# A change to a kernel

A Trainium2 kernel in Tile for eight cores. Each change is traced through the code before it is run; then its result is given, and at the end why.

## The inputs

From the reference program:

~~~python
kernel_name = 'mk_adj_preln_d1_adj_r2_5f6166'
_drawn_inputs = setup_float32
def setup_float32(seed: int=0):
    np.random.seed(seed)
    _w = jnp.asarray
    def _rec_inputs():
        import jax
        import jax.numpy as jnp
        _gk = jax.random.key(0)
        x = 7.22e-05 + 1 * jax.random.normal(jax.random.fold_in(_gk, 1), (64, 128, 1024), jnp.float32)
        _a = jax.random.bernoulli(jax.random.fold_in(_gk, 2), 0.03125, (128, 128))
        _a = jnp.logical_or(_a, jnp.swapaxes(_a, -1, -2))
        _a = jnp.logical_or(_a, jnp.eye(128, dtype=bool))
        _af = _a.astype(jnp.float32)
        _af = _af * jax.random.uniform(jax.random.fold_in(_gk, 3), (128, 128), jnp.float32, 0.05, 0.27663)
        adj = _af
        return (x, adj)
    x, adj = _rec_inputs()
    def _L0_gnn_setup():
        import jax, jax.numpy as jnp
        import numpy as np
        N, B, T = (1024, 16, 128)
        key = jax.random.key(0)
        k1, k2, k3, k4 = jax.random.split(key, 4)
        x = jax.random.normal(k1, (B, T, N), dtype=jnp.float32)
        weight = jax.random.normal(k2, (T, T), dtype=jnp.float32) * (1.0 / np.sqrt(T))
        bias = jax.random.normal(k3, (T,), dtype=jnp.float32) * 0.01
        u = jax.random.uniform(k4, (N * N, 2), dtype=jnp.float32, minval=1e-06, maxval=1.0 - 1e-06)
        gumbel = -jnp.log(-jnp.log(u))
        return {'x': x, 'weight': weight, 'bias': bias, 'gumbel': gumbel}
    _L0_gnn_all = _L0_gnn_setup()
    _L0_gnn_in = {k: v for k, v in _L0_gnn_all.items() if k in ('bias', 'gumbel')}
    del _L0_gnn_all
    return {'x': x, 'adj': adj, 'L0_gnn_bias': _L0_gnn_in['bias'], 'L0_gnn_gumbel': _L0_gnn_in['gumbel']}
def setup_float32(seed=0):
    import zlib
    import numpy as np
    out = dict(_drawn_inputs(seed))
    spreads = {}
    factors = {'L0_gnn_bias': 6.683, 'L0_gnn_gumbel': 5.902}
    for name, (base, spread) in spreads.items():
        noise = np.random.default_rng([zlib.crc32(name.encode()), seed]).standard_normal(out[name].shape)
        drawn = base * np.exp(spread * noise) if base else spread * noise
        out[name] = jnp.asarray(drawn.astype(out[name].dtype))
    for name, factor in factors.items():
        out[name] = (out[name] * factor).astype(out[name].dtype)
    return out
def setup_inputs():
    return {k: jnp.asarray(v).astype(jnp.bfloat16) for k, v in setup_float32(0).items()}
~~~

## The kernel

This version passes the check below.

~~~python
from concourse import mybir
import concourse.bass as bass
from concourse.libnrt import PhysicalAddress, logical_to_physical_core_id, get_dma_mask_from_physical
G = [list(range(8))]
BF = mybir.dt.bfloat16
F32 = mybir.dt.float32
U8 = mybir.dt.uint8
U16 = mybir.dt.uint16
ALU = mybir.AluOpType
ACT = mybir.ActivationFunctionType
NB = 8
def input_shard_spec():
    return {"x": (("core_a", "core_b", "hbm"), None, None)}
def peers(arm):
    rank = arm.logical % 8
    base = arm.logical - rank
    out = []
    for r in range(8):
        pa = PhysicalAddress.from_phys(logical_to_physical_core_id(base + r))
        out.append((pa.pnc, pa.rid, get_dma_mask_from_physical(arm.pa.phys, pa.phys)))
    return rank, out
def kernel(tc, ins, outs):
    nc = tc.nc
    x, wt, bias, gum = ins["x"], ins["adj"], ins["L0_gnn_bias"], ins["L0_gnn_gumbel"]
    out = outs[0]
    Pool = mybir.EngineType.Pool
    SP = mybir.EngineType.SP
    V, S, T, P = nc.vector, nc.scalar, nc.tensor, nc.gpsimd
    with tc.sbuf_pool(name="sbuf", bufs=1) as pool, tc.psum_pool(name="ps", bufs=7) as pp:
        def bank():
            return pp.tile([128, 512], F32, name="bank")
        def tl(shape, dt, name):
            return pool.tile(shape, dt, name=name)
        xs = tl([128, NB, 1024], BF, "xs")
        u = tl([128, NB, 1024], BF, "u")
        xw = tl([128, 8, NB, 128], BF, "xw")
        recv = tl([128, 7, NB, 1024], BF, "recv")
        slot = lambda i, a, b: recv[:, i, a:b, :].rearrange("p a b -> p (a b)")
        gc = slot(0, 2, 4).rearrange("p (k q j c) -> p k q j c", k=8, q=4, c=2)
        gr = slot(0, 4, 6)
        gp = slot(0, 6, 8).rearrange("p (c k d) -> p c k d", c=2, k=8)
        junk, junk2 = slot(1, 2, 3), slot(1, 4, 5)
        dg = slot(1, 3, 4).rearrange("p (b t) -> p b t", b=NB)
        nm8 = [slot(5, 2 + c, 3 + c).bitcast(U8).rearrange("p (r d k) -> p r d k", r=8, k=2) for c in range(4)]
        nmu = [slot(5, 2 + c, 3 + c).bitcast(U16) for c in range(4)]
        nmb = [slot(6, 2 + k, 3 + k) for k in range(6)] + [slot(4, 2 + k, 3 + k) for k in range(2)]
        rv = recv[:].rearrange("p r b n -> p r (b n)").rearrange("p r (q b n) -> p r q b n", q=4, b=NB)
        a2a = tl([128, 8, 128], BF, "a2a")
        hs = slot(1, 5, 6).rearrange("p (k d) -> p k d", k=8)
        xnt = tl([128, 128], BF, "xnt")
        xno = tl([128, 128], BF, "xno")
        xna = tl([128, 8, 128], BF, "xna")
        nmo = tl([128, 8, 128], BF, "nmo")
        nmo8 = tl([128, 4, 128, 2], U8, "nmo8")
        adjo = tl([128, 8, 128], BF, "adjo")
        ngd = tl([128, 8, 128], F32, "ngd")
        ngs = tl([128, 8, 128], F32, "ngs")
        qt = ngd[:].rearrange("p k d -> p (k d)").rearrange("p (a b) -> p a b", a=2)
        sqf = ngs[:].rearrange("p k d -> p (k d)")[:, 0:512].bitcast(BF).rearrange("p (k d) -> p k d", k=8)
        wsd = tl([128, 4, 8, 32], BF, "wsd")
        wa = [tl([128, 8, 8, 32], BF, f"wa{q}") for q in range(4)]
        drw = [tl([128, 8, 32], F32, f"drw{q}") for q in range(4)]
        dgt = tl([128, 4, 8, 32], BF, "dgt")
        dgq = [dgt[:, q] for q in range(4)]
        degc = tl([128, 1], F32, "degc")
        dcol1 = tl([128, 1], F32, "dcol1")
        rn0 = tl([128, 1], F32, "rn0")
        simb = slot(2, 6, 8).bitcast(F32).rearrange("p (k d) -> p k d", k=8)
        xraw = tl([128, 128], BF, "xraw")
        rcol = tl([128, 8, 1], F32, "rcol")
        dcol = tl([128, 8, 1], F32, "dcol")
        idb = tl([128, 128], BF, "idb")
        idn = tl([128, 128], BF, "idn")
        idf = tl([128, 128], F32, "idf")[:]
        onesb = tl([128, 128], BF, "onesb")
        ebig = tl([128, 128], BF, "ebig")
        wsb = tl([128, 128], BF, "wsb")
        wb = tl([128, NB, 128], BF, "wb")
        bsb = tl([128, 1], F32, "bsb")
        bsbb = tl([128, 1], BF, "bsbb")
        st = tl([128, NB, 2, 6], F32, "st")
        mv = tl([128, NB, 2], F32, "mv")
        rstd = tl([128, NB], F32, "rstd")
        asum = tl([128, NB], F32, "asum")
        nm32 = tl([128, NB], F32, "nm32")
        nmean = tl([128, NB], F32, "nmean")
        epst = tl([128, 1], F32, "epst")
        sq = slot(2, 2, 3).bitcast(F32)[:, 0:128]
        rn = tl([128, 1], F32, "rn")
        dmask = tl([128, 1], F32, "dmask")
        sqs = slot(3, 4, 5).bitcast(F32)[:, 0:128]
        fl = lambda t, a, b: t[:, a:b, :].rearrange("p k d -> p (k d)")
        pid = nc.sync.partition_id()
        pida = S.partition_id()
        pidp = P.partition_id()
        xv = x.rearrange("b t n -> t b n")
        gcp = gum.rearrange("(q k j z m) c -> q j k z (m c)", q=4, k=8, j=32, z=4)
        gvr = gum.rearrange("(i j) c -> i (j c)", j=1024)
        pieces = [(0, b, b + 1) for b in range(4)] + [(0, 4, 6), (0, 6, 8)] + [(1, b, b + 2) for b in (0, 2, 4, 6)] + [(2, 0, 2), (2, 2, 4), (2, 4, 8), (3, 0, 4), (3, 4, 8)]
        ONE = 10
        semi = lambda i, g: 2 * i + g if i < ONE else ONE + i
        res = u[:].rearrange("p b n -> p (b n)").rearrange("p (q b n) -> p q b n", q=4, b=NB)
        ov = out.rearrange("(r b) t n -> t r b n", r=8)
        def view(t, q, a, b):
            return t[:, q, a:b, :]
        def exchange(cc, send, get, first=(), hooks={}, base=10):
            for arm in tc.SwitchCoreId([Pool], n=128):
                rank, ps = peers(arm)
                p = ps[0]
                if rank == 0:
                    for f in first:
                        f()
                for i in (send if rank != 0 else get):
                    pc = pieces[i]
                    q, a, b = pc
                    step = min(b - a, 2)
                    if rank != 0:
                        for a0 in range(a, b, step):
                            part = (q, a0, a0 + step)
                            cc.remote_dma(view(rv[:, rank - 1], *part), view(res, *part), remote_sem=cc.sems[base + semi(i, rank // 4)], pid=p[0], routing_id=p[1], dma_engine_mask=p[2])
                        if i in hooks:
                            hooks[i]()
                    else:
                        for g, rs, inc in ((0, range(1, 4), 48), (1, range(4, 8), 32)) if i < ONE else ((0, range(1, 8), 80),):
                            cc.wait_inc(cc.sems[base + semi(i, g)], inc * ((b - a) // step), acquire=[view(rv[:, r - 1], *pc) for r in rs])
        def write(regs, eng):
            def one(r, q, a, b):
                eng.dma_start(out=ov[:, r, a:b, 256 * q:256 * q + 256], in_=view(rv[:, r - 1] if r else res, q, a, b))
            for arm in tc.Switch(regs, 8):
                if arm == 0:
                    one(0, *pieces[0])
                    one(0, *pieces[1])
                    for i, (q, a, b) in enumerate(pieces):
                        if i > 1:
                            one(0, q, a, b)
                        for r, e in ((1, 4), (4, 8)):
                            for a0 in range(a, b):
                                eng.dma_start(out=ov[:, r:e, a0, 256 * q:256 * q + 256], in_=rv[:, r - 1:e - 1, q, a0, :])
        def evac(q, a, n, ps):
            pin = ps[:, 0:256 * n].rearrange("p (b n) -> p b n", b=n)
            xo = xs[:, a:a + n, 256 * q:256 * q + 256]
            tt = qt[:, (a // 2) % 2, 256 * (a % 2):256 * (a % 2) + 256 * n].rearrange("p (b n) -> p b n", b=n)
            for i in range(n):
                V.tensor_tensor(out=tt[:, i, :].rearrange("p (r j) -> p r j", r=8), in0=pin[:, i, :].rearrange("p (r j) -> p r j", r=8), in1=drw[q][:], op=ALU.mult)
            pin = tt
            V.scalar_tensor_tensor(out=res[:, q, a:a + n, :], in0=pin, scalar=bsb[:, 0:1], in1=xo, op0=ALU.add, op1=ALU.add)
        def main(q, a, n):
            ps = bank()
            for i in range(n):
                for k in range(8):
                    T.matmul(ps[:, 256 * i:256 * i + 256], lhsT=xw[:, k, a + i, :], rhs=wa[q][:, :, k, :], start=i == 0 and k == 0, stop=i == n - 1 and k == 7, skip_group_check=True)
            return ps
        wps = pp.tile([128, 512], F32, name="warm", bufs=1)
        def warm(n):
            for i in range(n):
                T.matmul(wps[:], lhsT=idb[:], rhs=xs[:, 0, 0:512], start=True, stop=True)
        with tc.manual_schedule(), tc.collective(replica_groups=G, shared_outs=[recv[:], a2a[:], xna[:], dcol[:], rcol[:]] + [w[:] for w in wa], sems=10 + ONE + len(pieces)) as cc:
            def bcast(dst, src, i, pat="R p f -> S p R f", **kw):
                return cc.remote_dma_broadcast_einops(dst, src, remote_sem=cc.sems[i], **(kw or dict(repeat=pat)))
            for b in range(NB):
                nc.sync.dma_start(out=xs[:, b, :], in_=xv[:, b, :])
                if b == 1:
                    nc.sync.dma_start(out=wsb[:], in_=wt[:, :])
            for q in range(4):
                nc.sync.dma_start(out=gr[32 * q:32 * q + 32, :], in_=gvr[bass.ds(pid * 32 + q * 256, 32), :])
            for q2 in range(4):
                for q in range(4):
                    nc.sync.dma_start(out=gc[32 * q2:32 * q2 + 32, :, q, :, :].rearrange("p k j c -> p k (j c)"), in_=gcp[q2][:, :, q, bass.ds(pid * 64, 64)])
            nc.sync.dma_start(out=bsbb[:], in_=bias.rearrange("(t o) -> t o", o=1))
            def diag(t, v, base):
                P.memset(t, base)
                P.affine_select(out=t, in_=t, compare_op=ALU.not_equal, fill=v, base=0, pattern=[[-1, 128]], channel_multiplier=1)
            diag(idb[:], 1.0, 0.0)
            diag(idn[:], -1.0, 0.0)
            diag(idf, 1.0, 0.0)
            diag(ebig[:], 1e30, 0.0)
            P.memset(onesb[:], 1.0)
            V.memset(epst[:], 1e-5)
            S.activation(out=rstd[:, 0:1], in_=epst[:], func=ACT.Sqrt)
            hps = [(bank(), 0, 512), (bank(), 512, 256), (bank(), 768, 256)]
            col = lambda t, b: t[:, b:b + 1]
            mean = {}
            def dve_sum(b):
                V.tensor_scalar(out=junk2, in0=xs[:, b, :], scalar1=1.0, scalar2=0.0, op0=ALU.mult, op1=ALU.add, accum_out=col(asum, b))
                V.tensor_scalar(out=col(nm32, b), in0=col(asum, b), scalar1=-1.0 / 32768, scalar2=None, op0=ALU.mult)
                V.tensor_scalar(out=col(nmean, b), in0=col(asum, b), scalar1=-1.0 / 1024, scalar2=None, op0=ALU.mult)
                mean[b] = (col(nmean, b), ALU.add)
            def act_sum(b):
                S.activation(out=junk, in_=xs[:, b, :], func=ACT.Identity, accum_out=col(asum, b))
                P.tensor_scalar(out=col(nm32, b), in0=col(asum, b), scalar1=-1.0 / 32768, scalar2=None, op0=ALU.mult)
                P.tensor_scalar(out=col(nmean, b), in0=col(asum, b), scalar1=-1.0 / 1024, scalar2=None, op0=ALU.mult)
                mean[b] = (col(nmean, b), ALU.add)
            def act_sq(b):
                S.activation(out=junk, in_=xs[:, b, :], func=ACT.Square, scale=1.0 / 32, bias=col(nm32, b), accum_out=mv[:, b, 1:2])
            def bns(b, h):
                V.bn_stats(out=st[:, b, h, :], in_=xs[:, b, 512 * h:512 * h + 512])
            def agg(b):
                V.bn_aggr(out=mv[:, b, :], in_=st[:, b, :, :])
                mean[b] = (mv[:, b, 0:1], ALU.subtract)
            def act_std(a, b):
                S.activation(out=rstd[:, a:b], in_=mv[:, a:b, 1], func=ACT.Sqrt, bias=epst[:])
            def mku(b):
                m, op0 = mean[b]
                V.tensor_scalar(out=u[:, b, :].rearrange("p (r q j) -> p r q j", r=8, q=4), in0=xs[:, b, :].rearrange("p (q r j) -> p r q j", q=4, r=8),
                                scalar1=m, scalar2=0.0, op0=op0, op1=ALU.max)
            def rec(a, b):
                V.reciprocal(out=rstd[:, a:b], in_=rstd[:, a:b])
            def mkdg(b, e):
                e.tensor_scalar(out=dg[:, b, :], in0=idb[:], scalar1=col(rstd, b), scalar2=None, op0=ALU.mult)
            def mkwb(b, e):
                e.tensor_scalar(out=wb[:, b, :], in0=wsb[:], scalar1=col(rstd, b), scalar2=None, op0=ALU.mult)
            def hmm(*bs):
                for hp, o, n in hps:
                    for b in bs:
                        T.matmul(hp[:, 0:n], lhsT=dg[:, b, :], rhs=u[:, b, o:o + n], start=b == 0, stop=b == NB - 1)
            xwps = {}
            def xwmm(b, h):
                ps = xwps.get((b, h)) or bank()
                xwps[b, h] = ps
                for i in range(4):
                    k = 4 * h + i
                    T.matmul(ps[:, 128 * i:128 * i + 128], lhsT=u[:, b, 128 * k:128 * k + 128], rhs=wb[:, b, :], start=i == 0, stop=i == 3)
            def xwev(b, h):
                S.copy(xw[:, 4 * h:4 * h + 4, b, :], xwps[b, h][:].rearrange("p (k o) -> p k o", k=4))
            grv = gr.rearrange("p (q r j c) -> p c q r j", q=4, r=8, c=2)
            def gcopy(c, q):
                P.tensor_copy(gp[:, c, :, 32 * q:32 * q + 32], grv[:, c, q, :, :])
            dve_sum(0)
            act_sq(0)
            bns(1, 0)
            mku(0)
            bns(1, 1)
            agg(1)
            act_sum(2)
            act_std(0, 2)
            act_sum(4)
            act_sq(2)
            bns(3, 0)
            mku(1)
            bns(3, 1)
            rec(0, 2)
            mkdg(0, P)
            mkdg(1, P)
            mkwb(0, P)
            agg(3)
            mku(2)
            act_std(2, 4)
            act_sum(6)
            act_sq(4)
            bns(5, 0)
            mku(3)
            bns(5, 1)
            rec(2, 4)
            mkdg(2, P)
            mkdg(3, P)
            gcopy(0, 0)
            agg(5)
            mku(4)
            act_std(4, 6)
            act_sq(6)
            bns(7, 0)
            mku(5)
            bns(7, 1)
            rec(4, 6)
            agg(7)
            mkdg(4, V)
            mkdg(5, P)
            for q in range(1, 4):
                gcopy(0, q)
            mku(6)
            act_std(6, 8)
            mku(7)
            rec(6, 8)
            mkdg(6, V)
            mkdg(7, V)
            hmm(0)
            hmm(1)
            xwmm(0, 0)
            xwmm(0, 1)
            hmm(2)
            hmm(3)
            hmm(4)
            hmm(5)
            hmm(6, 7)
            for q in range(4):
                S.copy(gp[:, 1, :, 32 * q:32 * q + 32], grv[:, 1, q, :, :])
            P.tensor_tensor(out=gp[:, 1, bass.ds(pidp, 1), :], in0=gp[:, 1, bass.ds(pidp, 1), :], in1=ebig[:].unsqueeze(1), op=ALU.subtract)
            mkwb(1, P)
            gps = [bank(), bank()]
            def gmm(h, a, b):
                for i in range(a, b):
                    o = gps[h][:, 128 * i:128 * i + 128]
                    T.matmul(o, lhsT=gp[:, 1, 4 * h + i, :], rhs=idb[:], start=i == 0, stop=False, skip_group_check=True)
                    T.matmul(o, lhsT=gp[:, 0, 4 * h + i, :], rhs=idn[:], start=False, stop=i == 3, skip_group_check=True)
            def gmin(a, b):
                V.tensor_tensor(out=fl(ngs, a, b), in0=gps[a // 4][:, 128 * (a % 4):128 * (a % 4) + 128 * (b - a)], in1=fl(ngd, a, b), op=ALU.min)
            gmm(0, 0, 4)
            gmm(1, 0, 4)
            xwmm(1, 0)
            V.tensor_copy(fl(hs, 0, 4), hps[0][0][:])
            S.copy(fl(hs, 4, 6), hps[1][0][:, 0:256])
            S.copy(fl(hs, 6, 8), hps[2][0][:, 0:256])
            inc = bcast(a2a[:], hs, 0, rearrange="R p S f -> S p R f")
            cc.wait_inc(cc.sems[0], inc, acquire=[a2a[:]])
            for b in range(2, 8):
                mkwb(b, V)
            for a in (0, 4):
                V.tensor_tensor(out=ngd[:, a:a + 4, :].rearrange("p k (q j) -> p k q j", q=4), in0=gc[:, a:a + 4, :, :, 1], in1=gc[:, a:a + 4, :, :, 0], op=ALU.subtract)
            gmin(0, 2)
            xwev(0, 0)
            xwev(0, 1)
            xwev(1, 0)
            sp = bank()
            for r in range(8):
                T.matmul(sp[:, 0:128], lhsT=a2a[:, r, :], rhs=idb[:], start=r == 0, stop=r == 7)
            raw = bank()
            for r in range(8):
                T.matmul(raw[:, 0:128], lhsT=idb[:], rhs=a2a[:, r, :], start=r == 0, stop=r == 7)
            S.activation(out=sq, in_=sp[:, 0:128], func=ACT.Square, accum_out=rn[:])
            S.activation(out=rn0[:], in_=rn[:], func=ACT.Sqrt)
            S.copy(xraw[:], raw[:, 0:128])
            inc = bcast(xna[:], xraw[:], 1)
            V.tensor_scalar(out=rn[:], in0=rn0[:], scalar1=6.4e-11, scalar2=None, op0=ALU.max)
            V.reciprocal(out=rn[:], in_=rn[:])
            V.tensor_scalar(out=xnt[:], in0=sp[:, 0:128], scalar1=rn[:], scalar2=None, op0=ALU.mult)
            gmin(2, 4)
            incr = bcast(rcol[:], rn[:], 1)
            npz = bank()
            T.matmul(npz[:, 0:128], lhsT=xnt[:], rhs=idb[:], start=True, stop=True)
            S.copy(xno[:], npz[:, 0:128])
            gmin(4, 8)
            cc.wait_inc(cc.sems[1], inc + incr, acquire=[xna[:], rcol[:]])
            xwmm(1, 1)
            xwev(1, 1)
            T.matmul(wps[:, 0:256], lhsT=idb[:], rhs=xs[:, 0, 0:256], start=True, stop=True)
            xwps[2, 0] = bank()
            sims = [bank(), bank(), bank()]
            grp = {k: (sims[0], k) if k < 1 else (sims[1], k - 1) if k < 4 else (sims[2], k - 4) for k in range(8)}
            simk = lambda k: grp[k][0][:, 128 * grp[k][1]:128 * grp[k][1] + 128]
            for k in range(8):
                T.matmul(simk(k), lhsT=xna[:, k, :], rhs=xno[:], start=k in (0, 1, 4), stop=k in (0, 3, 7))
            for c in range(4):
                for k in (2 * c, 2 * c + 1):
                    V.scalar_tensor_tensor(out=nmo8[:, c, :, k % 2], in0=simk(k), scalar=rcol[:, k, :], in1=ngs[:, k, :], op0=ALU.mult, op1=ALU.is_gt)
                inc = bcast(nm8[c].rearrange("p r d k -> p r (d k)"), nmo8[:, c].rearrange("p d k -> p (d k)"), 2 + c)
                P.tensor_copy(nmo[:, 2 * c:2 * c + 2, :], nmo8[:, c].rearrange("p d k -> p k d"))
                for k in ((0,), (1, 2, 3), (), (4, 5, 6, 7))[c]:
                    S.activation(out=simb[:, k, :], in_=simk(k), func=ACT.Copy, scale=rcol[:, k, :])
                if c < 3:
                    bh = ((2, 0), (2, 1), (3, 0))[c]
                    xwmm(*bh)
                    if c < 2:
                        xwev(*bh)
                    else:
                        warm(1)
            for c in range(4):
                cc.wait_inc(cc.sems[2 + c], inc, acquire=[nm8[c]])
            def mkadj(a, b):
                V.tensor_tensor(out=fl(adjo, a, b), in0=fl(simb, a, b), in1=fl(ngd, a, b), op=ALU.is_gt)
            def vlo(c):
                V.tensor_scalar(out=nmb[2 * c].bitcast(U16), in0=nmu[c], scalar1=1, scalar2=14, op0=ALU.bitwise_and, op1=ALU.logical_shift_left)
            def vhi(c):
                V.tensor_scalar(out=nmb[2 * c + 1].bitcast(U16), in0=nmu[c], scalar1=6, scalar2=0x4000, op0=ALU.logical_shift_left, op1=ALU.bitwise_and)
            def shi(c):
                S.activation(out=nmb[2 * c + 1].rearrange("p (r d) -> p r d", r=8), in_=nm8[c][:, :, :, 1], func=ACT.Copy, scale=2.0)
            for h in range(2):
                V.tensor_scalar(out=nmb[0].bitcast(U16)[:, 512 * h:512 * h + 512], in0=nmu[0][:, 512 * h:512 * h + 512], scalar1=1, scalar2=14, op0=ALU.bitwise_and, op1=ALU.logical_shift_left)
            for h in range(2):
                V.tensor_scalar(out=nmb[1].bitcast(U16)[:, 512 * h:512 * h + 512], in0=nmu[0][:, 512 * h:512 * h + 512], scalar1=6, scalar2=0x4000, op0=ALU.logical_shift_left, op1=ALU.bitwise_and)
            vlo(1)
            vhi(1)
            vlo(2)
            vhi(2)
            vlo(3)
            vhi(3)
            mkadj(0, 4)
            mkadj(4, 8)
            xwev(3, 0)
            cps = [bank(), bank()]
            for k, m in [(k, m) for k in range(4) for m in range(8)] + [(k, m) for g in (4, 6) for h in range(2) for k in (g, g + 1) for m in range(4 * h, 4 * h + 4)]:
                T.matmul(cps[m // 4][:, 128 * (m % 4):128 * (m % 4) + 128], lhsT=nmb[k][:, 128 * m:128 * m + 128], rhs=nmo[:, k, :],
                         start=k == 0 and m % 4 == 0, stop=k == 7 and m % 4 == 3, skip_group_check=True)
            def ps4(h, a, b):
                return cps[h][:].rearrange("p (m d) -> p m d", m=4)[:, :, a:b]
            wv = lambda q, n, k: wsd[:, q:q + n, k:k + 4, :].rearrange("p q k j -> p k q j")
            dv = lambda t, a, b: t[:, :, a:b].rearrange("p k (q j) -> p k q j", j=32)
            def wsq(h, q, n):
                a, b = 32 * q, 32 * (q + n)
                S.activation(out=sqf[:, 4 * h:4 * h + 4, a:b], in_=ps4(h, a, b), func=ACT.Square)
            def wmul(h, q, n):
                a, b = 32 * q, 32 * (q + n)
                V.tensor_tensor(out=wv(q, n, 4 * h), in0=dv(sqf[:, 4 * h:4 * h + 4], a, b), in1=dv(adjo[:, 4 * h:4 * h + 4], a, b), op=ALU.mult)
            def wsend(q, a=0, b=8):
                return bcast(wa[q][:, :, a:b, :].rearrange("p r k j -> p r (k j)"), wsd[:, q, a:b, :].rearrange("p k j -> p (k j)"), 7 + min(q, 2))
            wsq(0, 0, 1)
            wsq(0, 1, 3)
            wsq(1, 0, 1)
            wsq(1, 1, 3)
            wmul(0, 0, 1)
            wmul(1, 0, 1)
            incq = wsend(0)
            wmul(0, 1, 3)
            wmul(1, 1, 3)
            for b, h in ((3, 1), (4, 0), (4, 1), (5, 0)):
                xwmm(b, h)
            xwev(3, 1)
            xwev(4, 0)
            dre = bank()
            for h in range(2):
                for q in range(4):
                    for k in range(4 * h, 4 * h + 4):
                        T.matmul(dre[32 * q:32 * q + 32, 0:1], lhsT=wsd[:, q, k, :], rhs=onesb[:, 0:1], start=k == 0, stop=k == 7, skip_group_check=True, tile_position=(0, 32 * q))
            V.tensor_scalar(out=degc[:], in0=dre[:, 0:1], scalar1=4.0, scalar2=None, op0=ALU.max)
            V.tensor_scalar(out=dmask[:], in0=dre[:, 0:1], scalar1=6.0, scalar2=None, op0=ALU.is_gt)
            V.reciprocal(out=degc[:], in_=degc[:])
            S.activation(out=dcol1[:], in_=degc[:], func=ACT.Sqrt, scale=dmask[:])
            inc = bcast(dcol[:], dcol1[:], 6)
            wsend(1)
            wsend(2, 0, 6)
            xwev(4, 1)
            xwmm(5, 1)
            xwmm(6, 0)
            xwmm(6, 1)
            V.tensor_copy(bsb[:], bsbb[:])
            cc.wait_inc(cc.sems[6], inc, acquire=[dcol[:]])
            for q in range(4):
                P.tensor_tensor(out=dgq[q], in0=idf[:, 32 * q:32 * q + 32].unsqueeze(1).broadcast_to([128, 8, 32]), in1=dcol[:].broadcast_to([128, 8, 32]), op=ALU.mult)
            def drow(q):
                ps = bank()
                T.matmul(ps[:, 0:256], lhsT=onesb[:], rhs=dgq[q].rearrange("p k j -> p (k j)"), start=True, stop=True)
                S.copy(drw[q][:].rearrange("p k j -> p (k j)"), ps[:, 0:256])
            cc.wait_inc(cc.sems[7], incq, acquire=[wa[0][:]])
            cc.wait_inc(cc.sems[8], incq, acquire=[wa[1][:]])
            def wscale(q, ks, e):
                for k in ks:
                    if e is S:
                        S.activation(out=wa[q][:, :, k, :], in_=wa[q][:, :, k, :], func=ACT.Copy, scale=dcol[:, k, :])
                    else:
                        V.tensor_scalar(out=wa[q][:, :, k, :], in0=wa[q][:, :, k, :], scalar1=dcol[:, k, :], scalar2=None, op0=ALU.mult)
            wscale(0, (0, 1, 2, 4, 5, 6), V)
            wscale(0, (3, 7), S)
            pb = [bank(), bank()]
            def mm0(b, ks):
                for k in ks:
                    T.matmul(pb[b][:, 0:256], lhsT=xw[:, k, b, :], rhs=wa[0][:, :, k, :], start=k == 0, stop=k == (6, 7)[b], skip_group_check=True)
            mm0(0, (0, 3, 1))
            drow(0)
            mm0(0, (2, 7, 4, 5, 6))
            mm0(1, range(8))
            xwev(5, 0)
            xwev(5, 1)
            xwev(6, 0)
            xwev(6, 1)
            evac(0, 0, 1, pb[0])
            evac(0, 1, 1, pb[1])
            wscale(1, range(4), S)
            evac(0, 2, 1, main(0, 2, 1))
            evac(0, 3, 1, main(0, 3, 1))
            wscale(1, range(4, 6), V)
            for b in (4, 5):
                evac(0, b, 1, main(0, b, 1))
            xwmm(7, 0)
            xwmm(7, 1)
            xwev(7, 0)
            xwev(7, 1)
            wscale(1, range(6, 8), V)
            for b in (6, 7):
                evac(0, b, 1, main(0, b, 1))
            for q in range(1, 4):
                drow(q)
            w3 = lambda: (wsend(2, 6, 8), wsend(3))
            exchange(cc, range(6), (), (w3,), {5: w3})
            exchange(cc, (), range(6))
            cc.wait_inc(cc.sems[9], 3 * incq, acquire=[wa[2][:], wa[3][:]])
            for q in range(1, 4):
                for a in range(0, 8, 2):
                    evac(q, a, 2, main(q, a, 2))
                    if q < 3 and a < 4:
                        wscale(q + 1, range(2 * a, 2 * a + 4), V)
            exchange(cc, range(6, len(pieces)), range(6, len(pieces)))
        with tc.manual_schedule():
            write({SP: pid}, nc.sync)
~~~

## The check

Each version is built for the chip and then run in the instruction-level simulator with its race detector on. The run must end, and the outputs must be finite and agree with the reference within bounds. A version can fail by a data race, a semaphore race, a deadlock, NaN or inf, wrong values, a read of memory that it has not written, or a refusal by the build. The simulator fills memory that was never written with NaN and refuses most reads of bytes that still belong to an earlier tile. Tile gives a tile its slot at its first write; tiles of one tag take their slots in the order in which the code first writes them, while other ready work may be reordered; a deadlock over slots is found when the kernel is built.

## Change 1, to the kernel above

~~~diff
--- before.py
+++ after.py
@@ -96,8 +96,8 @@
         xv = x.rearrange("b t n -> t b n")
         gcp = gum.rearrange("(q k j z m) c -> q j k z (m c)", q=4, k=8, j=32, z=4)
         gvr = gum.rearrange("(i j) c -> i (j c)", j=1024)
-        pieces = [(0, b, b + 1) for b in range(4)] + [(0, 4, 6), (0, 6, 8)] + [(1, b, b + 2) for b in (0, 2, 4, 6)] + [(2, 0, 2), (2, 2, 4), (2, 4, 8), (3, 0, 4), (3, 4, 8)]
-        ONE = 10
+        pieces = [(0, b, b + 1) for b in range(4)] + [(0, 4, 5), (0, 5, 6), (0, 6, 7), (0, 7, 8)] + [(1, b, b + 2) for b in (0, 2, 4, 6)] + [(2, 0, 2), (2, 2, 4), (2, 4, 8), (3, 0, 4), (3, 4, 8)]
+        ONE = 12
         semi = lambda i, g: 2 * i + g if i < ONE else ONE + i
         res = u[:].rearrange("p b n -> p (b n)").rearrange("p (q b n) -> p q b n", q=4, b=NB)
         ov = out.rearrange("(r b) t n -> t r b n", r=8)
@@ -469,7 +469,7 @@
             for q in range(1, 4):
                 drow(q)
             w3 = lambda: (wsend(2, 6, 8), wsend(3))
-            exchange(cc, range(6), (), (w3,), {5: w3})
+            exchange(cc, range(8), (), (w3,), {7: w3})
             exchange(cc, (), range(6))
             cc.wait_inc(cc.sems[9], 3 * incq, acquire=[wa[2][:], wa[3][:]])
             for q in range(1, 4):
@@ -477,6 +477,6 @@
                     evac(q, a, 2, main(q, a, 2))
                     if q < 3 and a < 4:
                         wscale(q + 1, range(2 * a, 2 * a + 4), V)
-            exchange(cc, range(6, len(pieces)), range(6, len(pieces)))
+            exchange(cc, range(8, len(pieces)), range(8, len(pieces)))
         with tc.manual_schedule():
             write({SP: pid}, nc.sync)
~~~

### Trace

1. The hunks in order.
   - Hunk 1: `pieces` entries `(0, 4, 6), (0, 6, 8)` become four one-block entries (0,4,5), (0,5,6), (0,6,7), (0,7,8). The length goes from 15 to 17, and `ONE` from 10 to 12. This touches semaphore indices, views of `rv` and `res`, and the order of `write`.
   - Hunk 2: the first `exchange` sends `range(8)` with the hook at 7. The context line `exchange(cc, (), range(6))` is unaltered.
   - Hunk 3: the last `exchange` covers `range(8, len(pieces))` for both send and get.

2. Semaphores. `sems=10 + ONE + len(pieces)` is 10+12+17 = 39, so indices run 0..38. For i = 0, `semi` gives 0 and 1, with base 10 and 11. For i = 7, it gives 14 and 15, so 24 and 25. For i = 11, it gives 22 and 23, so 32 and 33. For i = 12, ONE + i = 24, so 34; for i = 16, 38. No index is shared and none is out of range.

3. Which pieces keep two semaphores? Formerly 0..9 covered all of q=0 and q=1; now 0..11 cover the same: eight q=0 pieces and (1,0,2)..(1,6,8). Pieces 12..16 are q=2 and q=3 with one semaphore each and an `inc` of 80, which is 48+32. The grouping is preserved.

4. Counts per piece. For (0,4,5), `step = min(b - a, 2)` = 1, so each sender issues one `remote_dma` and the wait is `inc * 1`: 48 and 32. The old (0,4,6) had step 2, also one transfer. For (2,4,8), now index 14, step is 2, with two transfers and 80*2 = 160. The amounts match the sends.

5. Source and destination. Sender r at i = 6 runs `cc.remote_dma(view(rv[:, rank - 1], *part), view(res, *part), ...)` with part (0,6,7): elements 1536..1791 of row r-1 of `recv`. At i = 7 it is 1792..2047. Row columns 0:2 of `recv` (elements 0..2047) are not among the local scratch slots, which all begin at column 2 or later. `res` for these blocks is written by `evac(0, 6, 1, ...)` and `evac(0, 7, 1, ...)` before the exchange in code. The smaller source views are whole written blocks.

6. Hook. `hooks[i]()` runs after the send of piece 7, and 7 lies in `range(8)`, so ranks 1..7 still issue `w3` once. Rank 0 runs it through `first`. `cc.sems[9]` receives the same three sends per core: `wsend(2, 0, 6)`, `wsend(2, 6, 8)` and `wsend(3)`. The `3 * incq` wait is unchanged, so no starvation appears here.

7. Receive side on rank 0. Does every sent piece get a wait? The first exchange has `get` = (). The second iterates `range(6)`: 0,1,2,3,4,5, which are now (0,0,1) through (0,5,6). The last iterates 8..16: (1,0,2) through (3,4,8). Pieces 6 and 7 appear in neither. Semaphores 22, 23, 24 and 25 are incremented by the seven senders, and no printed line waits on them. In the old list `range(6)` ended with (0,6,8), so blocks 6 and 7 were acquired.

8. Does anything else cover those bytes? `write` runs in rank 0's arm and, for q=0, a0=6 and 7, issues `eng.dma_start(out=ov[:, r:e, a0, 256 * q:256 * q + 256], in_=rv[:, r - 1:e - 1, q, a0, :])` for r..e = 1..4 and 4..8. Those reads take exactly the bytes of step 5. The only lines that link remote arrivals to this core are `cc.wait_inc(..., acquire=[...])`, and their acquire lists name blocks 0..5 of q=0 and q = 1..3.

9. Could waits on later pieces order the earlier ones? Piece 8 from the same sender is issued after 6 and 7. The Trainium skill's DMA page says that two DMAs through one engine are not ordered, and that the ordering an author has is the completion semaphore. It also says a semaphore increment lands after earlier writes of its own SDMA engine, which could make the bytes arrive in practice if the engine sets coincide. That is an accident of engine choice, not a wait on these transfers. The semaphore increments of pieces 6 and 7 remain unobserved.

10. Values. Many microseconds of q = 1..3 work separate the arrival from the write, so the bytes are probably present when read; NaN is unlikely to surface first. No wait has lost its increments, so a deadlock is not indicated. What the exit of `tc.collective` does with unawaited semaphores is not printed.

11. Rest of `write`. Pieces 0 and 1 come first, then `i > 1` for own data. The 17 pieces still tile q=0..3 and b=0..7 exactly once, so the output coverage is complete.

12. Weighing. Numbering, counts and hook hold. The stale `range(6)` leaves remote writes into blocks 6 and 7 of q=0 unordered with rank 0's output reads on every schedule. The forecast is a data race on `recv`; a semaphore complaint about the four unawaited semaphores is the lesser alternative.

Verdict before the run: it fails with a data race (chance of passing: 4 in 100).

### Result

The version failed with a data race.

~~~text
concourse.bass_interp.WorkerRaceCondition: Worker process crashed during simulation: 1 (exit code 1)
Worker 1 raised bass_rust.RaceCondition: Multi-core race on recv_103: prior op issued by core 2, current op issued by core 0 (detected on core 0)
READ(recv_103) without proper synchronization with prior op WRITE(recv_103) that updates collective_22_88 to 16, but this READ only waited on collective_22_88 >= 0. The current op is SDMA packets on HWDGE queue of SP (qSPDynamicHW) engines 0,1,2,3,4,5,6,7,8,9,10,11,12,13,14,15 (#49 on engine 0).
Prior Instruction I-809 :  PL RemoteDMAHostgenTriggerAnt wait:S[DVE_88]>=98 out=[dt.bfloat16@recv_103_set+9728:[[57344, 128], [1, 256]]] in=[dt.bfloat16@u_101_set+1536:[[8192, 128], [1, 256]]] local_sem_update=SyncUpdate(sync_type='semaphore', id=154, ant_name='DMAHOSTGEN2_88', update_mode='sem-add-imm', update_value=16, update_reg=None) dma_engine_masks=[65535] alu_ops=[0] n_srcs=[1] n_dsts=[1] dst_core_ids=[4] dst_routing_ids=[0] dst_write_sems=[123] dst_write_sem_names=['collective_22_88'] src_core_ids=[256] src_read_sems=[256] src_read_sem_names=['']  layer=timed_kernel
Current Instruction I-3929 :  SP DMACopy wait:S[DMAHW1_88]>=96 out=[dt.bfloat16@out_set+1835008:[[1024, 128], [1048576, 3], [1, 256]]] in=[dt.bfloat16@recv_103_set+1536:[[57344, 128], [8192, 3], [1, 256]]] queue=qSPDynamicHW mode=Copy oob_is_err=True cce_op=AluOpType.bypass single_packet=False ant_dge_precooked=True  update:S[DMAHW1_88]+=16 layer=timed_kernel
Prior Instruction Traceback:
File "kernel.py", line 472, in kernel
exchange(cc, range(8), (), (w3,), {7: w3})
File "kernel.py", line 120, in exchange
cc.remote_dma(view(rv[:, rank - 1], *part), view(res, *part), remote_sem=cc.sems[base + semi(i, rank // 4)], pid=p[0], routing_id=p[1], dma_engine_mask=p[2])
~~~

## Trying a fix

Step 7 found this fault: the middle call still reads `exchange(cc, (), range(6))`. The message's WRITE is element 1536 of `recv_103`, piece 6 sent by core 2 into row 1, counted on `collective_22_88`; core 0's output DMA I-3929 reads it having waited for >= 0. Piece 7 has the same gap.

~~~diff
--- before.py
+++ after.py
@@ -471,5 +471,5 @@
             w3 = lambda: (wsend(2, 6, 8), wsend(3))
             exchange(cc, range(8), (), (w3,), {7: w3})
-            exchange(cc, (), range(6))
+            exchange(cc, (), range(8))
             cc.wait_inc(cc.sems[9], 3 * incq, acquire=[wa[2][:], wa[3][:]])
             for q in range(1, 4):
~~~

With `range(8)` rank 0 declares 48 and 32 for pieces 6 and 7 on semaphores 22 to 25, and its reads of blocks 6 and 7 in `write` wait for them. The seven senders supply exactly those counts, one transfer each, so nothing should starve. The last call starts at 8, so no piece is waited for twice. The remaining risk is that 39 semaphores or the smaller pieces hide a second fault; the build and most of the run already got past them. Chance of passing: 93 in 100.

The patched version passed the check.

The run confirms that rank 0's missing waits were the fault; the patched version was not run on a chip. The patch cures it and keeps all four one-block pieces. The cause's "element 1536 of `recv_103`" is loose: that is the offset within row 1, and the write starts at 9728. The forecast's "most of the run" is unsupported, since the message does not show how far it got.

## Why change 1 failed

The deciding rule is settled from the tools' source: `cc.wait_inc` executes nothing by default and makes later accesses of its `acquire` buffers wait for the count. Before the change, piece 5 was `(0, 6, 8)`, so `range(6)` named these bytes. A chip can be harmed: rank 0 copies peer data with no wait for its arrival, and the Trainium skill's DMA page gives the completion semaphore as the ordering that an author has.

The trace in hindsight. The forecast was right. Step 7 decided it, and step 8 names the reads.

Step 10's "Many microseconds of q = 1..3 work separate the arrival from the write" has no support in the code. In `write`, SP reaches i=6 after only pieces 0..5, and no printed line holds it there for the q=1..3 work.

Step 9's suggestion about piece 8 gives these reads no protection: the acquire of piece 8 holds accesses of piece 8's bytes, not these reads, and `write` issues those accesses after the copies of pieces 6 and 7.

Step 10 left the exit of the collective open; the message shows that it did not order this read. Of step 12's two alternatives, the result was the data race, and the patched version passed with the receive range alone altered.

To carry over. When a list of exchanged pieces is split, check that the index ranges of the send and receive calls still cover the same pieces, including calls that the diff leaves unaltered.
